# A change to a kernel

A Trainium2 kernel in raw Bass for eight cores. Each change is traced through the code before it is run; then its result is given, and at the end why.

## The inputs

From the reference program:

~~~python
kernel_name = 'mk_seq_preln_d1_jaxref_1024_3f63fe'
def setup_inputs(seed: int = 0):
    np.random.seed(seed)
    _w = jnp.asarray
    def _L0_attn_setup():
        import jax, jax.numpy as jnp
        import numpy as np
        N_HEAD = 16
        HEAD_DIM = 64
        N_LATENTS = N_HEAD // 2
        PAGE_SIZE = 16
        ROPE_THETA = 10000.0
        def _apply_rope(x, theta=ROPE_THETA):
            B, H, T, D = x.shape
            pos = jnp.arange(T, dtype=jnp.float32)
            freqs = 1.0 / theta ** (jnp.arange(0, D, 2, dtype=jnp.float32) / D)
            ang = pos[:, None] * freqs[None, :]
            cos, sin = (jnp.cos(ang), jnp.sin(ang))
            xr = x.reshape(B, H, T, D // 2, 2)
            x0, x1 = (xr[..., 0], xr[..., 1])
            out = jnp.stack([x0 * cos - x1 * sin, x0 * sin + x1 * cos], axis=-1)
            return out.reshape(B, H, T, D)
        key = jax.random.key(seed)
        ks = jax.random.split(key, 9)
        B, T, C, D = (1, 2048, 1024, HEAD_DIM)
        L = N_LATENTS
        x = jax.random.normal(ks[0], (B, T, C), dtype=jnp.float32)
        w = lambda k, shp: jax.random.normal(k, shp, dtype=jnp.float32) * 0.02
        return {'x': x, 'Wq': w(ks[1], (C, C)), 'Wk': w(ks[2], (C, C)), 'Wv': w(ks[3], (C, C)), 'lat_k': jax.random.normal(ks[4], (1, L, D), dtype=jnp.float32) / np.sqrt(D), 'lat_v': jax.random.normal(ks[5], (1, L, D), dtype=jnp.float32) / np.sqrt(D), 'W_lk': w(ks[6], (D, C)), 'W_lv': w(ks[7], (D, C)), 'W_out': w(ks[8], (C, C))}
    _L0_attn_in = _L0_attn_setup()
    def _L0_ffn_setup():
        import jax, jax.numpy as jnp
        import numpy as np
        E = 8
        TOP_K = 2
        D = 1024
        H = 2 * D
        key = jax.random.key(seed)
        k0, k1, k2, k3, k4 = jax.random.split(key, 5)
        scale = 0.02
        x = jax.random.normal(k0, (4, 2048, D), dtype=jnp.float32)
        Wg = jax.random.normal(k1, (D, E), dtype=jnp.float32) * scale
        W1 = jax.random.normal(k2, (E, D, H), dtype=jnp.float32) * scale
        W2 = jax.random.normal(k3, (E, D, H), dtype=jnp.float32) * scale
        W3 = jax.random.normal(k4, (E, H, D), dtype=jnp.float32) * scale
        return {'x': x, 'Wg': Wg, 'W1': W1, 'W2': W2, 'W3': W3}
    _L0_ffn_in = _L0_ffn_setup()
    _d = {
        "L0_attn_x": _L0_attn_in["x"],
        "L0_attn_Wq": _L0_attn_in["Wq"],
        "L0_attn_Wk": _L0_attn_in["Wk"],
        "L0_attn_Wv": _L0_attn_in["Wv"],
        "L0_attn_lat_k": _L0_attn_in["lat_k"],
        "L0_attn_lat_v": _L0_attn_in["lat_v"],
        "L0_attn_W_lk": _L0_attn_in["W_lk"],
        "L0_attn_W_lv": _L0_attn_in["W_lv"],
        "L0_attn_W_out": _L0_attn_in["W_out"],
        "L0_ffn_Wg": _L0_ffn_in["Wg"],
        "L0_ffn_W1": _L0_ffn_in["W1"],
        "L0_ffn_W2": _L0_ffn_in["W2"],
        "L0_ffn_W3": _L0_ffn_in["W3"],
    }
    _x0 = _d["L0_attn_x"]
    _d["L0_attn_x"] = jax.random.normal(jax.random.fold_in(jax.random.key(seed), 1), (2, 8192, 1024), dtype=_x0.dtype)
    del _x0
    return _d
~~~

## The kernel

This version passes the check below. Parts that the changes do not touch are left out, as marked.

~~~python
import numpy as np
import ml_dtypes
import concourse.bass as bass
import concourse.mybir as mybir
from concourse import bacc
from concourse.bass_utils import run_bass_kernel_spmd
F32 = mybir.dt.float32
BF16 = mybir.dt.bfloat16
I32 = mybir.dt.int32
U32 = mybir.dt.uint32
AF = mybir.ActivationFunctionType
ALU = mybir.AluOpType
AX = mybir.AxisListType
B = 2
DM = 1024
NCH = 8
NPAIR = 8
NLAT = 8
PAGE = 16
FFND = 2048
NEXP = 8
NFC = 16
EPS = 1e-5
SCALE = 0.125
T = 8192
TT = 512
OWN = 2048
NBLK = 16
NTILE = 4
NXT = 16
NXB = 4
NKV = 5
NPB = 3
NQS = 6
NAT = 11
NWR = 14
NPIECE = 24 * NEXP
UNITS = []
for i_ in range(NTILE):
    for p_ in range(NPAIR):
        for k_ in range(8 * (i_ + 1)):
            if p_ % 4 == 0 and k_ == 8 * i_ + 7:
                UNITS.append(("lat", i_, p_, 0))
            UNITS.append(("key", i_, p_, 2 * k_))
HALVES = [(0,) if x[0] == "lat" else (0, 1) for x in UNITS]
NUMBER = {x: n for n, x in enumerate(UNITS)}
KEYU = [n for n, x in enumerate(UNITS) if x[0] == "key"]
KEYN = {u: n for n, u in enumerate(KEYU)}
SEGS = [(i, p, j) for i in range(NTILE) for p in range(NPAIR) for j in range(2 * i + 2)]
SEGN = {x: n for n, x in enumerate(SEGS)}
MEANS = [(w, hf) for hf in range(2) for w in range(3)]
FIRST = [("XL", 0), ("WL", 0, 0), ("WL", 1, 0), ("XL", 1), ("XL", 2), ("WL", 2, 0), ("XL", 3),
         ("WL", 0, 1), ("WL", 1, 1), ("WL", 2, 1)]
NZF = 32
def first_col(u):
    kind, i, p, kb = UNITS[u]
    return 0 if kind == "lat" or kb < 16 * i else 128 * ((kb - 16 * i) // 4)
def seg_of(u):
    kind, i, p, kb = UNITS[u]
    return SEGN[i, p, kb // 8]
def reckon():
    job = {}
    def put(item, engine, ns, *after):
        job[item] = (engine, ns, after)
    frees = {}
    def fill(kind, key, ns, evac, evac_engine, evac_ns, *after, more=()):
        if ns > 900:
            put((kind, *key), "PE", ns / 2, *after)
            put((kind + "+", *key), "PE", ns / 2, ((kind, *key), 0))
            end = (kind + "+", *key)
        else:
            put((kind, *key), "PE", ns, *after)
            end = (kind, *key)
        put(evac, evac_engine, evac_ns, (end, 120), *more)
        frees[(kind, *key)] = evac
    land, landx = 3000, 15000
    for a in range(NXT):
# ... lines 78 to 80 left out
        for b in range(4):
            m = 4 * a + b
            put(("XS", m), "SP", 60, *([(("ST", m - (4 if m < 6 else 2)), 100)] if m >= 4 else []))
            put(("ST", m), "DVE", 1500, (("XS", m), land), *([(("RS", a - NXB), 100)] if a >= NXB else []))
        put(("CL", a), "SP", 120, *([(("KE", a - NXB, 3, 1), 100), (("QE", (a - NXB) // 4, 3, 1), 100)] if a >= NXB else []))
        put(("RS", a), "ACT", 600, (("ST", 4 * a + 3), 150), *([(("VE", a - NXB, 3, 1), 0)] if a >= NXB else []))
# ... lines 87 to 89 left out
    put(("LL",), "POOL", 4000, (("XL", 3), 3000))
    fill("LK", (), 300, ("LKE",), "DVE", 200, (("LL",), land))
    for hf in range(2):
        fill("LV", (hf,), 900, ("LVE", hf), "DVE", 900, (("LL",), land))
    for hf in range(2):
        for w in (0, 1, 2):
            fill("CM", (w, hf), 3000, ("CA", w, hf), "ACT", 650, (("WL", w, hf), 14000),
                 more=[(("CE", *MEANS[MEANS.index((w, hf)) - 1]), 0)] if (w, hf) != (0, 0) else [])
            put(("CE", w, hf), "DVE", 2250, (("CA", w, hf), 150))
    def kq(a, g):
        for s in range(2):
            fill("KP", (a, g, s), 1740, ("KE", a, g, s), "DVE", 1320 if s == 0 else 2200,
                 (("XL", a), landx), (("CE", 0, g // 2), 0), (("RBE", a), -1))
        put(("KS", a, g), "POOL", 2200, (("KE", a, g, 1), 100))
    def qq(i, g):
        for s in range(2):
            fill("QP", (i, g, s), 1740, ("QE", i, g, s), "DVE", 1320 if s == 0 else 2200,
                 (("XL", 4 * i + 3), landx), (("CE", 2, g // 2), 0), (("RBE", 4 * i + 3), -1))
        put(("QS", i, g), "POOL", 2200, (("QE", i, g, 1), 100))
    def vv(a, hf):
        for tb in range(4):
            engine, ns = ("ACT", 600) if a < 8 else ("DVE", 680)
            fill("VP", (a, tb, hf), 1740, ("VE", a, tb, hf), engine, ns,
                 (("XL", a), landx), (("CE", 1, hf), 0), (("RS", a), -1))
        put(("VS", a, hf), "POOL", 1100, (("VE", a, 3, hf), 100))
    for i in range(4):
        ts = [4 * i + n for n in range(4)]
        for a in ts:
            fill("RB", (a,), 900, ("RBE", a), "DVE", 1400, (("RS", a), 150), (("CL", a), land))
        for a in ts:
            kq(a, 0)
        qq(i, 0)
        for a in ts:
            vv(a, 0)
        for g in (1, 2):
            for a in ts:
                kq(a, g)
            qq(i, g)
        qq(i, 3)
        for a in ts:
            vv(a, 1)
            kq(a, 3)
    for n in range(NZF):
        put(("ZF", n), "SP", 60, ((("ZF", n - 1), 9000) if n else (FIRST[-1], 25000)))
    for s, (i, p, j) in enumerate(SEGS):
        old = []
        if s >= NKV:
            io, po, jo = SEGS[s - NKV]
            old = [(("A", NUMBER["key", io, po, 8 * jo + 6]), 0)]
        need = [(("KS", 2 * j + n, p // 2), 3000) for n in range(2)]
        need += [(("VS", 2 * j + n, p // 4), 3000) for n in range(2)]
        put(("SL", s), "SP", 120, *old, *need)
    for P in range(NTILE * NPAIR):
        i, p = divmod(P, NPAIR)
        old = []
        if P >= NQS:
            io, po = divmod(P - NQS, NPAIR)
            old = [(("S", NUMBER["key", io, po, 16 * io + 14]), 0)]
        put(("QL", P), "SP", 60, (("QS", i, p // 2), 3000), *old)
    before = [None, None]
    for u, (kind, i, p, kb) in enumerate(UNITS):
        n = TT - first_col(u)
        ns = 170 + 1.43 * n
        cost = [(("QL", 8 * i + x), land) for x in (range(p, p + 4) if kind == "lat" else [p])]
        if kind == "key":
            cost.append((("SL", seg_of(u)), 5500))
        else:
            cost.append((("LKE",), 0))
        for h in HALVES[u]:
            if before[h] is not None:
                cost.append((before[h], -1))
        if u:
            cost.append((("S", u - 1), 0))
        put(("S", u), "PE", len(HALVES[u]) * n * 0.42, *cost)
        for h in HALVES[u]:
            more = []
            if kind == "key" and KEYN[u] >= NPB:
                more = [(("A", KEYU[KEYN[u] - NPB]), 100)]
            put(("E", u, h), "ACT", ns, (("S", u), -1 if HALVES[u] == (0, 1) and h == 0 else 120), *more)
            before[h] = ("E", u, h)
            if kind == "key" and kb >= 16 * i:
                put(("M", u, h), "DVE", 250, (("E", u, h), 120))
        if kind == "key":
            after = [(("M" if kb >= 16 * i else "E", u, h), 120) for h in (0, 1)]
            P = 8 * i + p
            if KEYN[u]:
                after.append((("A", KEYU[KEYN[u] - 1]), 0))
            if kb == 0 and P:
                after.append((("AC", P - 1), 100))
            if kb == 16 * i + 14:
                after.append((("E", NUMBER["lat", i, 4 * (p // 4), 0], 0), 120))
                after += [(("LVE", 0), 0), (("LVE", 1), 0)]
            put(("A", u), "PE", 50 + 0.94 * n + (240 if kb == 16 * i + 14 else 0), *after)
            if kb == 16 * i + 14:
                put(("AC", P), "DVE", 950, (("A", u), 150))
                fill("N", (P,), 250, ("NM", P), "DVE", 690, (("AC", P), 100))
    for b in range(NBLK):
        i, tb = divmod(b, 4)
        put(("XR", b), "SP", 60, *([(("XM", b - 2), 0), (("X2S", b - 2), 4000)] if b >= 2 else [(("NM", 4), 0)]))
        for hf in range(2):
            fill("OP", (b, hf), 1740, ("OE", b, hf), "DVE", 700, (("WO",), 14000),
                 *[((("NM", 8 * i + p)), 120) for p in range(NPAIR)], more=[(("XR", b), land)])
        put(("XN", b), "DVE", 1700, (("OE", b, 1), 0))
        put(("X2S", b), "SP", 60, (("OE", b, 1), 150))
        put(("R2", b), "ACT", 600, (("XN", b), 150))
        put(("XM", b), "DVE", 800, (("R2", b), 150), *([(("SC", b - 2), 5000)] if b >= 2 else []))
        fill("TR", (b,), 480, ("TE", b), "DVE", 800, (("XM", b), 120))
        fill("LG", (b,), 450, ("TP", b), "DVE", 2500, (("TE", b), 120))
        put(("GE", b), "ACT", 250, (("TP", b), 150))
        fill("RK", (b,), 150, ("PO", b), "DVE", 4500, (("TP", b), 120), more=[(("GE", b), 150)])
        put(("SC", b), "POOL", 2500, (("PO", b), 150), (("ZF", NZF - 1), 10000))
    last = [((k, a, 3, 1), 0) for a in range(12, 16) for k in ("KP+", "VP+")] + [(("QP+", 3, 3, 1), 0)]
    for n in range(NWR):
        put(("PL", n), "POOL", 1100, *last)
    rank = {}
    for item in job:
        if job[item][0] == "PE":
            kind = item[0]
            rank[item] = (0 if kind == "S" else 1 if kind == "N" else 2 if kind == "A" else
                          3 if kind in ("OP", "OP+", "TR", "LG", "RK", "KP+", "QP+", "VP+", "CM+") else 4, len(rank))
    left = {x: len(job[x][2]) for x in job}
    then = {x: [] for x in job}
    for x in job:
        for y, lag in job[x][2]:
            then[y].append((x, lag))
    at = {x: 0.0 for x in job}
    ready = {e: [] for e in ("PE", "ACT", "DVE", "POOL", "SP")}
    order = {e: [] for e in ready}
    free = {e: 0.0 for e in ready}
    begun = {}
    events = [(0.0, 0, "", None)]
    count = 0
    bank = [None, None]
    fills = 0
    half = mode = None
    late = {"ST": 6000}
    number = {x: n for n, x in enumerate(job)}
    for x in job:
        if not left[x]:
            ready[job[x][0]].append(x)
    over = set()
    while events:
        now, _, what, x = heapq_pop(events)
        if what == "end":
            over.add(x)
            for b in range(2):
                if bank[b] == x:
                    bank[b] = None
            for y, lag in then[x]:
                if lag >= 0:
                    left[y] -= 1
                    at[y] = max(at[y], now + lag)
                    if not left[y]:
                        ready[job[y][0]].append(y)
                        count += 1
                        heapq_push(events, (at[y], count, "", None))
        elif what == "soon":
            for y, lag in then[x]:
                if lag < 0:
                    left[y] -= 1
                    at[y] = max(at[y], now)
                    if not left[y]:
                        ready[job[y][0]].append(y)
        for e in ready:
            if free[e] > now:
                continue
            best = None
            for x in ready[e]:
                if at[x] > now:
                    continue
                if e == "PE":
                    if x in frees and (bank[fills % 2] is not None or half):
                        continue
                    key = rank[x]
                else:
                    key = (at[x] + late.get(x[0], 0), number[x])
                if best is None or key < best[0]:
                    best = (key, x)
            if best is None:
                continue
            x = best[1]
            ready[e].remove(x)
            order[e].append(x)
            begun[x] = now
            ns = job[x][1]
            if e == "PE":
                now_mode = "S" if x[0] == "S" else "F"
                ns += 100 if now_mode != mode else 0
                mode = now_mode
            if x in frees:
                bank[fills % 2] = frees[x]
                fills += 1
                half = x[0] + "+" if (x[0] + "+", *x[1:]) in job else None
            elif half and x[0] == half:
                half = None
            free[e] = now + ns
            count += 1
            heapq_push(events, (now + ns, count, "end", x))
            count += 1
            heapq_push(events, (max(now, now + ns - 230), count, "soon", x))
    assert len(over) == len(job), [(x, [y for y, _ in job[x][2] if y not in over]) for x in job if x not in over and job[x][0] == "PE"][:12]
    return order, max(free.values()), begun
def heapq_push(heap, x):
    heap.append(x)
    n = len(heap) - 1
    while n and heap[(n - 1) // 2][:2] > heap[n][:2]:
        heap[n], heap[(n - 1) // 2] = heap[(n - 1) // 2], heap[n]
        n = (n - 1) // 2
def heapq_pop(heap):
    top = heap[0]
    x = heap.pop()
    if heap:
        heap[0] = x
        n = 0
        while True:
            m = 2 * n + 1
            if m >= len(heap):
                break
            if m + 1 < len(heap) and heap[m + 1][:2] < heap[m][:2]:
                m += 1
            if heap[n][:2] <= heap[m][:2]:
                break
            heap[n], heap[m] = heap[m], heap[n]
            n = m
    return top
def ge(eng, sem, value):
    if value > 0:
        eng.wait_ge(sem, value)
SEMS = (
    "ld_c ld_l ld_w0 ld_w1 ld_w2 ld_wo ld_q0 ld_q1 ld_q2 ld_q3 ld_q4 ld_q5 ld_s0 ld_s1 ld_r0 ld_r1 "
    "ld_s2 ld_s3 ld_x0 ld_x1 ld_x2 ld_x3 ld_t0 ld_t1 ld_t2 ld_t3 ld_kv0 ld_kv1 ld_kv2 ld_kv3 ld_kv4 "
    "st_k0 st_k1 st_v0 st_v1 st_z st_x0 st_x1 st_g0 st_g1 "
    "g_ms "
    "p_lk p_lv p_cm p_rb p_k p_q p_v p_s p_a p_n p_o p_t p_l p_r p_ct "
    "a_rate a_mean a_v a_exp a_rate2 a_gate a_x "
    "d_lk d_lv d_cm d_stat d_tab d_k d_q d_v d_mask d_acc d_nrm d_o d_st2 d_xn d_xt d_top d_pos d_m d_x "
    "ld_g0 ld_g1 ld_g2 st_y p_xt p_uv p_y p_yt a_si a_ye d_xe d_h d_yt "
    "ld_a0 ld_a1 g_y0 g_y1 d_sum st_o0 st_o1 "
)
def build_nc():
    nc = bacc.Bacc("TRN2", target_bir_lowering=False, dynamic_dma_scratch_size=8192)
    order, _, _ = reckon()
    nth = {}
    tally = {}
    for engine, items in order.items():
        for x in items:
            tally[engine, x[0]] = tally.get((engine, x[0]), 0) + 1
            nth[x] = tally[engine, x[0]]
    fills = [x for x in order["PE"] if x[0] in ("LK", "LV", "CM", "RB", "KP", "QP", "VP", "N", "OP", "TR", "LG", "RK")]
    bank_of = {x: n % 2 for n, x in enumerate(fills)}
    bank_before = {x: (fills[n - 2] if n >= 2 else None) for n, x in enumerate(fills)}
    sco = {}
    for x in order["PE"]:
        if x[0] == "S":
            for h in HALVES[x[1]]:
                sco[x[1], h] = len(sco) + 1
    slot_before = {}
    held = [None, None]
    for x in order["PE"]:
        if x[0] == "S":
            for h in HALVES[x[1]]:
                slot_before[x[1], h] = held[h]
                held[h] = ("E", x[1], h)
    rot = [x for x in order["DVE"] if x[0] in ("KE", "QE") and x[3] == 1]
    rot_n = {(("K" if x[0] == "KE" else "Q"), x[1], x[2]): n for n, x in enumerate(rot)}
    assert [("K" if x[0] == "KS" else "Q", x[1], x[2]) for x in order["POOL"] if x[0] in ("KS", "QS")] == list(rot_n)
    vst = [x[1:] for x in order["POOL"] if x[0] == "VS"]
    vst_n = {x: n for n, x in enumerate(vst)}
    def inp(name, shape, dt=F32):
        return nc.dram_tensor(name, shape, dt, kind="ExternalInput").ap()
    xt = inp("xt", [NXT, 128, NCH * TT])
    xr = inp("xr", [T, DM])
    wk = inp("wk", [128, NCH * DM])
    wq = inp("wq", [128, NCH * DM])
    wv = inp("wv", [128, NCH * DM])
    wo = inp("wo", [128, NCH * DM])
    wlk = inp("wlk", [64, DM])
    wlv = inp("wlv", [64, DM])
    latk = inp("latk", [64, NLAT])
    latv = inp("latv", [64, 32])
    wg = inp("wg", [128, NCH * NEXP])
    wuvy = inp("wuvy", [NPIECE, 128, 2048])
    tabs = inp("tabs", [NXT, 128, 2 * TT], BF16)
    masks = inp("masks", [128, 4, 128], BF16)
    cst = inp("cst", [128, 5, 128], BF16)
    csf = inp("csf", [128, 160])
    y_out = nc.dram_tensor("y_out", [OWN, DM], F32, kind="ExternalOutput").ap()
    k_scr = nc.dram_tensor("k_scr", [DM, T], BF16).ap()
    q_scr = nc.dram_tensor("q_scr", [DM, OWN], BF16).ap()
    v_scr = nc.dram_tensor("v_scr", [NPAIR, 128, T // 128 * 132], BF16).ap()
    x2_scr = nc.dram_tensor("x2_scr", [OWN, DM], F32).ap()
    g_scr = nc.dram_tensor("g_scr", [NEXP * OWN, DM], BF16).ap()
    y_scr = nc.dram_tensor("y_scr", [NEXP * OWN, DM], BF16).ap()
    S = {name: nc.alloc_semaphore(name) for name in SEMS.split()}
    W = [nc.alloc_semaphore(f"ld_p{n}") for n in range(NWR)]
    place = [8320]
    def sb(name, shape, dt, at=None):
        size = int(np.prod(shape[1:])) * (2 if dt == BF16 else 4)
        size = -(-size // 32) * 32
        off = place[0] if at is None else at
        if at is None:
            place[0] += size
        assert off + size <= 229344, (name, off + size)
        return nc.alloc_sbuf_tensor_at(name, shape, dt, offset=off)
# ... lines 394 to 403 left out
    wg_sb = sb("wg_sb", [128, NCH, NEXP], BF16)
    lk_sb = sb("lk_sb", [128, NPAIR, 32], BF16)
    lv_sb = sb("lv_sb", [128, NPAIR, 2, 66], BF16)
    posl = sb("posl", [128, NBLK, 2], I32)
# ... lines 408 to 442 left out
    wo_sb = sb("wo_sb", [128, NCH, DM], BF16)
    kseg = sb("kseg", [128, NKV, 1024], BF16)
    vseg = sb("vseg", [128, NKV, 8, 2, 66], BF16)
    xs0at = place[0]
    prob = sb("prob", [128, NPB, 2, 2, TT], BF16)
# ... lines 448 to 454 left out
    qsl = sb("qsl", [128, NQS, TT], BF16)
# ... lines 456 to 476 left out
    ps = [nc.alloc_psum_tensor(f"ps{n}", [128, 2, 512], F32) for n in range(4)]
    pS, pA, pF = ps[0:2], ps[2], ps[3]
    def fbank(x):
        return pF[:, bank_of[x], :]
    def second(x):
        return (x[0] + "+", *x[1:]) if (x[0] + "+", *x[1:]) in nth else x
    def sums(qt, hd):
        at = 66 * (2 * (qt % 2) + hd)
        return pA[:, qt // 2, at:at + 65]
    def cols(u):
        return slice(first_col(u), TT)
    with nc.Block() as blk:
        @blk.sync
        def _(sp):
# ... lines 491 to 493 left out
            for x in order["SP"]:
# ... lines 495 to 513 left out
                elif kind == "SL":
                    s = x[1]
                    i, p, j = SEGS[s]
                    if s >= NKV:
                        io, po, jo = SEGS[s - NKV]
                        sp.wait_ge(S["p_a"], nth["A", NUMBER["key", io, po, 8 * jo + 6]])
                    for n in (rot_n["K", 2 * j, p // 2], rot_n["K", 2 * j + 1, p // 2]):
                        sp.wait_ge(S[f"st_k{n % 2}"], 32 * (n // 2 + 1))
                    for n in (vst_n[2 * j, p // 4], vst_n[2 * j + 1, p // 4]):
                        sp.wait_ge(S[f"st_v{n % 2}"], 16 * (n // 2 + 1))
                    sp.dma_start(out=kseg[:, s % NKV, :], in_=k_scr[128 * p:128 * (p + 1), 1024 * j:1024 * (j + 1)]).then_inc(S[f"ld_kv{s % NKV}"], 16)
                    sp.dma_start(out=vseg[:, s % NKV, :, :, :].rearrange("p k h c -> p (k h c)"), in_=v_scr[p, :, 1056 * j:1056 * (j + 1)]).then_inc(S[f"ld_kv{s % NKV}"], 16)
                elif kind == "QL":
                    P = x[1]
                    i, p = divmod(P, NPAIR)
                    if P >= NQS:
                        io, po = divmod(P - NQS, NPAIR)
                        sp.wait_ge(S["p_s"], sco[NUMBER["key", io, po, 16 * io + 14], 1])
                    n = rot_n["Q", i, p // 2]
                    sp.wait_ge(S[f"st_k{n % 2}"], 32 * (n // 2 + 1))
                    sp.dma_start(out=qsl[:, P % NQS, :], in_=q_scr[128 * p:128 * (p + 1), TT * i:TT * (i + 1)]).then_inc(S[f"ld_q{P % NQS}"], 16)
                elif kind == "XR":
                    b = x[1]
                    if b >= 2:
                        sp.wait_ge(S["d_xn"], nth["XM", b - 2])
                        sp.wait_ge(S[f"st_x{b % 2}"], 16 * (b // 2))
                    else:
# ... lines 541 to 579 left out
        def _(g):
            g.memset(mean_b[:, :], 1.0 / DM).then_inc(S["g_ms"], 1)
            g.memset(lk_sb[:, :, :], 0.0).then_inc(S["g_ms"], 1)
            g.memset(lv_sb[:, :, :, :], 0.0)
            g.memset(vsb[:, :, :, :, :, :].rearrange("p a r k h c -> p (a r k h) c")[:, :, 64:66], 1.0).then_inc(S["g_ms"], 1)
            g.memset(selsum[:, :], 0.0).then_inc(S["g_ms"], 1)
            g.memset(zero[:, :], 0.0).then_inc(S["g_ms"], 1)
            def first_load(x):
                n = FIRST.index(x) - 2
                if n >= 0:
                    old = FIRST[n]
                    if old[0] == "XL":
                        g.wait_ge(S[f"ld_x{old[1]}"], 16)
                    else:
                        g.wait_ge(S[f"ld_w{old[1]}"], 16 * (old[2] + 1))
            with g.register("top") as bound:
                g.reg_mov(bound, NEXP * OWN - 1)
# ... lines 597 to 671 left out
        def _(pe):
            def bank_free(x):
                old = bank_before[x]
                if old is None:
                    return
                kind, key = old[0], old[1:]
                if kind == "LK":
                    pe.wait_ge(S["d_lk"], 1)
# ... lines 680 to 693 left out
                elif kind == "OP":
                    pe.wait_ge(S["d_o"], nth["OE", *key])
                elif kind == "TR":
                    pe.wait_ge(S["d_xt"], nth["TE", *key])
                elif kind == "LG":
                    pe.wait_ge(S["d_top"], nth["TP", *key])
                elif kind == "RK":
# ... lines 701 to 703 left out
            for x in order["PE"]:
# ... lines 705 to 716 left out
                elif kind == "LV":
                    for r in range(4):
                        m = pe.matmul(fbank(x)[32 * r:32 * (r + 1), :], latv_sb[0:64, :],
                                      wlv_sb[0:64, 512 * x[1]:512 * (x[1] + 1)], tile_position=(0, 32 * r))
                    m.then_inc(S["p_lv"], 1)
                elif kind in ("CM", "CM+"):
# ... lines 723 to 736 left out
                    m.then_inc(S["p_rb"], 1)
                elif kind in ("KP", "KP+"):
                    a, gq, s = x[1:]
                    first = ("KP", a, gq, s)
                    if kind == "KP":
                        pe.wait_ge(S["d_cm"], nth["CE", 0, gq // 2])
                        pe.wait_ge(S[f"ld_x{a % NXB}"], 16 * (a // NXB + 1))
                    for kc in half:
                        m = pe.matmul(fbank(first), wk_sb[:, kc, 256 * gq + 128 * s:256 * gq + 128 * (s + 1)], xb[:, a % NXB, kc, :],
                                      start=kc == 0, stop=kc == 7)
                    if kind == "KP+":
                        m.then_inc(S["p_k"], 1)
                elif kind in ("QP", "QP+"):
                    i, gq, s = x[1:]
                    first = ("QP", i, gq, s)
                    if kind == "QP":
                        pe.wait_ge(S["d_cm"], nth["CE", 2, gq // 2])
                        for n in range(4):
                            pe.wait_ge(S[f"ld_x{n}"], 16 * (i + 1))
                    for n in range(4):
                        if kind == "QP" and n >= 2 or kind == "QP+" and n < 2:
                            continue
                        for kc in range(NCH):
                            m = pe.matmul(fbank(first)[:, 128 * n:128 * (n + 1)], wq_sb[:, kc, 256 * gq + 128 * s:256 * gq + 128 * (s + 1)],
                                          xb[:, n, kc, 0:128], start=kc == 0, stop=kc == 7)
                    if kind == "QP+":
                        m.then_inc(S["p_q"], 1)
                elif kind in ("VP", "VP+"):
                    a, tb, hf = x[1:]
                    first = ("VP", a, tb, hf)
                    if kind == "VP":
                        pe.wait_ge(S["d_cm"], nth["CE", 1, hf])
                        pe.wait_ge(S[f"ld_x{a % NXB}"], 16 * (a // NXB + 1))
                    for kc in half:
                        m = pe.matmul(fbank(first), xb[:, a % NXB, kc, 128 * tb:128 * (tb + 1)], wv_sb[:, kc, 512 * hf:512 * (hf + 1)],
                                      start=kc == 0, stop=kc == 7)
                    if kind == "VP+":
                        m.then_inc(S["p_v"], 1)
                elif kind == "S":
                    u = x[1]
                    what, i, p, kb = UNITS[u]
                    if what == "lat":
                        for pr in range(p, p + 4):
                            P = 8 * i + pr
                            pe.wait_ge(S[f"ld_q{P % NQS}"], 16 * (P // NQS + 1))
                        pe.wait_ge(S["d_lk"], 1)
                    else:
                        P, s = 8 * i + p, seg_of(u)
                        pe.wait_ge(S[f"ld_q{P % NQS}"], 16 * (P // NQS + 1))
                        pe.wait_ge(S[f"ld_kv{s % NKV}"], 32 * (s // NKV + 1))
                    for h in HALVES[u]:
                        if slot_before[u, h] is not None:
                            pe.wait_ge(S["a_exp"], nth[slot_before[u, h]])
                        if what == "lat":
                            for r in range(4):
                                for hd in range(2):
                                    m = pe.matmul(pS[h][32 * r:32 * (r + 1), hd, :], lk_sb[64 * hd:64 * (hd + 1), p + r, :],
                                                  qsl[64 * hd:64 * (hd + 1), (8 * i + p + r) % NQS, :], tile_position=(64 * hd, 32 * r))
                        else:
                            k0 = 128 * ((kb + h) % 8)
                            for hd in range(2):
                                m = pe.matmul(pS[h][:, hd, cols(u)], kseg[64 * hd:64 * (hd + 1), s % NKV, k0:k0 + 128],
                                              qsl[64 * hd:64 * (hd + 1), P % NQS, cols(u)])
                        m.then_inc(S["p_s"], 1)
                elif kind == "A":
                    u = x[1]
                    what, i, p, kb = UNITS[u]
                    P, s, slot = 8 * i + p, seg_of(u), KEYN[u] % NPB
                    last = kb == 16 * i + 14
                    if kb == 0 and P:
                        pe.wait_ge(S["d_acc"], nth["AC", P - 1])
                    if last:
                        pe.wait_ge(S["a_exp"], nth["E", NUMBER["lat", i, 4 * (p // 4), 0], 0])
                        pe.wait_ge(S["d_lv"], 2)
                    for h in (0, 1):
                        if kb >= 16 * i:
                            pe.wait_ge(S["d_mask"], nth["M", u, h])
                        else:
                            pe.wait_ge(S["a_exp"], nth["E", u, h])
                        for hd in range(2):
                            for qt in range(first_col(u) // 128, 4):
                                m = pe.matmul(sums(qt, hd), prob[:, slot, h, hd, 128 * qt:128 * (qt + 1)], vseg[:, s % NKV, (kb + h) % 8, hd, 0:65],
                                              start=kb + h == 0 and hd == 0 and qt % 2 == 0, stop=False, skip_group_check=True)
                    if last:
                        for hd in range(2):
                            for qt in range(4):
                                m = pe.matmul(sums(qt, hd), plat[:, (2 * i + p // 4) % 2, hd, 128 * qt:128 * (qt + 1)], lv_sb[:, p, hd, 0:65],
                                              start=False, stop=True, skip_group_check=True)
                    m.then_inc(S["p_a"], 1)
                elif kind == "N":
                    P = x[1]
                    pe.wait_ge(S["d_acc"], nth["AC", P])
                    for qt in range(4):
                        m = pe.transpose(fbank(x).bitcast(BF16)[:, 128 * qt:128 * (qt + 1)],
                                         atq[:, P % 2, qt, :, :].rearrange("p h c -> p (h c)"), ident_b)
                    m.then_inc(S["p_n"], 1)
                elif kind in ("OP", "OP+"):
                    b, hf = x[1:]
                    i, tb = divmod(b, 4)
                    first = ("OP", b, hf)
                    if kind == "OP":
                        pe.wait_ge(S["ld_wo"], 16)
                        pe.wait_ge(S["d_nrm"], nth["NM", 8 * i + 7])
# ... lines 840 to 842 left out
                    if kind == "OP+":
                        m.then_inc(S["p_o"], 1)
                elif kind == "TR":
                    b = x[1]
                    pe.wait_ge(S["d_xn"], nth["XM", b])
                    for kc in range(NCH):
                        m = pe.transpose(fbank(x).bitcast(BF16)[:, 128 * kc:128 * (kc + 1)], xn2[:, b % 2, 128 * kc:128 * (kc + 1)], ident_b)
                    m.then_inc(S["p_t"], 1)
                elif kind == "LG":
                    pe.wait_ge(S["d_xt"], nth["TE", x[1]])
                    for kc in range(NCH):
                        m = pe.matmul(fbank(x)[:, 0:NEXP], xn2t[:, kc, :], wg_sb[:, kc, :], start=kc == 0, stop=kc == 7)
# ... lines 855 to 864 left out
            def rows_in(n):
                pe.wait_ge(S[f"ld_g{n % 3}"], 16 * (n // 3 + 1))
                if n >= 2:
                    pe.wait_ge(S["d_xe"], n - 1)
                for kc in range(NCH):
                    m = pe.transpose(ps[2][:, n % 2, :].bitcast(BF16)[:, 128 * kc:128 * (kc + 1)], xrow[:, n % 3, 128 * kc:128 * (kc + 1)], ident_b)
                m.then_inc(S["p_xt"], 1)
            def rows_out(y):
                pe.wait_ge(S["a_ye"], y + 1)
                if y >= 2:
                    pe.wait_ge(S["d_yt"], y - 1)
                for n in range(8):
                    m = pe.transpose(ps[3][:, y % 2, :].bitcast(BF16)[:, 128 * n:128 * (n + 1)],
                                     ytm[:, y % 3, n // 4, 128 * (n % 4):128 * (n % 4 + 1)], ident_b)
                m.then_inc(S["p_yt"], 1)
# ... lines 880 to 885 left out
            for e in range(NEXP):
# ... lines 887 to 889 left out
                for c in range(NFC):
                    piece = 24 * e + c
                    for h in range(2):
                        v = 32 * e + 2 * c + h
                        if h == 0:
                            pe.wait_ge(W[piece % NWR], 16 * (piece // NWR + 1))
                        if e and v == 32 * e:
                            pe.wait_ge(S["a_ye"], 16 * e - 1)
                        elif e and v == 32 * e + 1:
                            rows_out(16 * e - 1)
                            pe.wait_ge(S["d_yt"], 16 * e)
# ... lines 901 to 936 left out
        def _(a):
# ... lines 938 to 940 left out
            for x in order["ACT"]:
# ... lines 942 to 972 left out
                elif kind == "E":
                    u, h = x[1:]
                    what, i, p, kb = UNITS[u]
                    a.wait_ge(S["p_s"], sco[u, h])
                    if what == "lat":
                        if 2 * i + p // 4 >= 2:
                            a.wait_ge(S["p_a"], nth["A", NUMBER["key", i - 1, p + 3, 16 * (i - 1) + 14]])
                        out = plat[:, (2 * i + p // 4) % 2, :, :]
                    else:
                        if KEYN[u] >= NPB:
                            a.wait_ge(S["p_a"], nth["A", KEYU[KEYN[u] - NPB]])
                        out = prob[:, KEYN[u] % NPB, h, :, cols(u)]
                    a.activation(out, pS[h][:, :, cols(u)], AF.Exp, scale=SCALE).then_inc(S["a_exp"], 1)
                elif kind == "R2":
                    b = x[1]
                    a.wait_ge(S["d_st2"], nth["XN", b])
                    if b >= 2:
                        a.wait_ge(S["d_xn"], nth["XM", b - 2])
                    ge(a, S["a_rate2"], nth[x] - 1)
                    a.activation(rln2[:, :], mv2[:, b % 2, 1:2], AF.Ln, bias=eps_t).then_inc(S["a_x"], 1)
# ... lines 993 to 1011 left out
        def _(v):
# ... lines 1013 to 1015 left out
            for x in order["DVE"]:
                kind = x[0]
                if kind == "LKE":
                    v.wait_ge(S["p_lk"], 1)
                    v.tensor_copy(lk_sb[:, :, 0:8], fbank(("LK",))[:, 0:64].rearrange("p (r c) -> p r c", c=8)).then_inc(S["d_lk"], 1)
                elif kind == "LVE":
                    hf = x[1]
# ... lines 1023 to 1053 left out
                elif kind in ("KE", "QE"):
# ... lines 1055 to 1069 left out
                    if s == 0:
                        if n:
                            old = rot[n - 1]
                            v.wait_ge(S["d_k" if old[0] == "KE" else "d_q"], nth[old])
                        v.tensor_tensor(d1, got, co, ALU.mult)
                        v.tensor_tensor(d3, got, si, ALU.mult).then_inc(sem, 1)
# ... lines 1076 to 1093 left out
                elif kind == "M":
                    u, h = x[1:]
                    what, i, p, kb = UNITS[u]
                    v.wait_ge(S["a_exp"], nth["E", u, h])
                    c0 = first_col(u)
                    part = prob[:, KEYN[u] % NPB, h, :, c0:c0 + 128]
                    v.tensor_tensor(part, part, mask_sb[:, (kb + h) % 4, :].unsqueeze(1).broadcast_to([128, 2, 128]), ALU.mult).then_inc(S["d_mask"], 1)
                elif kind == "AC":
                    P = x[1]
                    i, p = divmod(P, NPAIR)
                    v.wait_ge(S["p_a"], nth["A", NUMBER["key", i, p, 16 * i + 14]])
                    if P >= 2:
                        v.wait_ge(S["p_n"], nth["N", P - 2])
# ... lines 1107 to 1112 left out
                elif kind == "NM":
                    P = x[1]
                    v.wait_ge(S["p_n"], nth["N", P])
                    if P >= NAT:
                        io, po = divmod(P - NAT, NPAIR)
                        v.wait_ge(S["p_o"], max(nth["OP+", 4 * io + n, hf] for n in range(4) for hf in range(2)))
                    v.tensor_copy(attnb[:, P % NAT, :], fbank(("N", P)).bitcast(BF16)[:, 0:TT]).then_inc(S["d_nrm"], 1)
                elif kind == "OE":
# ... lines 1121 to 1125 left out
                elif kind == "XN":
                    b = x[1]
                    v.wait_ge(S["d_o"], nth["OE", b, 1])
                    if b >= 2:
                        v.wait_ge(S["d_xn"], nth["XM", b - 2])
                    ge(v, S["d_st2"], nth[x] - 1)
                    v.bn_stats(st62[:, 0, :], x2[:, b % 2, 0:512])
# ... lines 1133 to 1136 left out
                elif kind == "XM":
# ... lines 1138 to 1140 left out
                    if b >= 2:
                        v.wait_ge(S[f"st_g{b % 2}"], 32 * (b // 2))
                        v.wait_ge(S["p_t"], nth["TR", b - 2])
                    v.tensor_scalar(xn2[:, b % 2, :], x2[:, b % 2, :], mv2[:, b % 2, 0:1], rate2[:, b % 2, 0:1],
                                    ALU.subtract, ALU.mult).then_inc(S["d_xn"], 1)
                elif kind == "TE":
                    b = x[1]
                    v.wait_ge(S["p_t"], nth["TR", b])
                    if b:
                        v.wait_ge(S["p_l"], nth["LG", b - 1])
                    v.tensor_copy(xn2t[:, :, :].rearrange("p c n -> p (c n)"), fbank(("TR", b)).bitcast(BF16)).then_inc(S["d_xt"], 1)
                elif kind == "TP":
                    b = x[1]
                    w = b % 2
                    v.wait_ge(S["p_l"], nth["LG", b])
                    if b >= 2:
                        v.wait_ge(S["d_pos"], nth["PO", b - 2])
                    v.tensor_copy(lgt[:, w, :], fbank(("LG", b))[:, 0:NEXP]).then_inc(S["d_x"], 1)
                    v.wait_ge(S["d_x"], done + 1)
                    v.max(top8[:, w, :], lgt[:, w, :]).then_inc(S["d_x"], 1)
# ... lines 1161 to 1216 left out
            def rows_in(n):
                t = n % 16
                v.wait_ge(S["p_xt"], n + 1)
                v.tensor_copy(xtm[:, :, :, 32 * t:32 * (t + 1)],
                              ps[2][:, n % 2, :].bitcast(BF16).rearrange("p (c j i) -> p c j i", c=NCH, j=4)).then_inc(S["d_xe"], 1)
            def rows_out(y):
                c, h = divmod(y % 16, 2)
                v.wait_ge(S["p_yt"], y + 1)
                if y % 16 == 0 and y:
                    v.wait_ge(S["st_y"], y)
                v.tensor_copy(ytok[:, 8 * h:8 * (h + 1), 128 * c:128 * (c + 1)],
                              ps[3][:, y % 2, :].bitcast(BF16).rearrange("p (n c) -> p n c", c=128)).then_inc(S["d_yt"], 1)
# ... lines 1229 to 1253 left out
def host_constants(q):
# ... lines 1255 to 1262 left out
    tabs = np.stack([np.tile(np.cos(ang), (4, 1)), np.tile(np.sin(ang), (4, 1))], axis=1).reshape(128, 2, NXT, TT)
# ... lines 1264 to 1281 left out
def by_partition(w):
    w = np.asarray(w, dtype=np.float32)
    return np.ascontiguousarray(w.reshape(-1, 128, w.shape[1]).transpose(1, 0, 2)).reshape(128, -1)
# ... lines 1285 to 1308 left out
        in_maps.append(dict(shared, xr=xp, xt=np.ascontiguousarray(xt).reshape(NXT, 128, NCH * TT),
                            tabs=tabs, masks=masks, cst=cst, csf=csf))
    return in_maps
def assemble(results):
    out = np.empty((B, T, DM), np.float32)
    for c in range(8):
        b, q = c // 4, c % 4
        y = np.asarray(results[c]["y_out"])
        for n in range(NBLK):
            out[b, 128 * (4 * n + q):128 * (4 * n + q + 1), :] = y[128 * n:128 * (n + 1)]
    return out
def kernel(L0_attn_x, L0_attn_Wq, L0_attn_Wk, L0_attn_Wv, L0_attn_lat_k,
           L0_attn_lat_v, L0_attn_W_lk, L0_attn_W_lv, L0_attn_W_out,
           L0_ffn_Wg, L0_ffn_W1, L0_ffn_W2, L0_ffn_W3):
    in_maps = make_in_maps(L0_attn_x, L0_attn_Wq, L0_attn_Wk, L0_attn_Wv, L0_attn_lat_k, L0_attn_lat_v,
                           L0_attn_W_lk, L0_attn_W_lv, L0_attn_W_out, L0_ffn_Wg, L0_ffn_W1, L0_ffn_W2, L0_ffn_W3)
    nc = build_nc()
    res = run_bass_kernel_spmd(nc, in_maps, core_ids=list(range(8)))
    return assemble(res.results)
~~~

## The check

Each version is built for the chip and then run in the instruction-level simulator with its race detector on. The run must end, and the outputs must be finite and agree with the reference within bounds. A version can fail by a data race, a semaphore race, a deadlock, NaN or inf, wrong values, a read of memory that it has not written, or a refusal by the build. The simulator fills memory that was never written with NaN and refuses most reads of bytes that still belong to an earlier tile. The race detector takes semaphore waits and drains, with what follows from them, as order. Queue order serves between TensorE's matmuls and transposes, except in the row-tile case below; on another engine it does not order a compute instruction's write after an earlier compute instruction's read, whatever the distance. It also counts as data races, when nothing orders them, two engines on one PSUM bank and 32-partition quadrant, reads included; two matmuls from different row tiles of one tiling mode into one bank and quadrant; and two Pool instructions in which different Q7 cores both read or both write the same 16 partitions, the cores being counted from each operand's start partition. A wait on an engine's compute instruction covers its earlier compute instructions. Most reads of SBUF or PSUM bytes last written under another tensor's name are refused, padding included.

## Change 1, to the kernel above

~~~diff
--- before.py
+++ after.py
@@ -144,7 +144,7 @@
         old = []
         if P >= NQS:
             io, po = divmod(P - NQS, NPAIR)
-            old = [(("S", NUMBER["key", io, po, 16 * io + 14]), 0)]
+            old = [(("S", NUMBER["key", io, po, 16 * io + 14], 1), 0)]
         put(("QL", P), "SP", 60, (("QS", i, p // 2), 3000), *old)
     before = [None, None]
     for u, (kind, i, p, kb) in enumerate(UNITS):
@@ -156,16 +156,17 @@
         else:
             cost.append((("LKE",), 0))
         for h in HALVES[u]:
-            if before[h] is not None:
-                cost.append((before[h], -1))
-        if u:
-            cost.append((("S", u - 1), 0))
-        put(("S", u), "PE", len(HALVES[u]) * n * 0.42, *cost)
+            more = [(before[h], -1)] if before[h] is not None else []
+            if h:
+                more.append((("S", u, 0), 0))
+            elif u:
+                more.append((("S", u - 1, HALVES[u - 1][-1]), 0))
+            put(("S", u, h), "PE", n * 0.42, *cost, *more)
         for h in HALVES[u]:
             more = []
             if kind == "key" and KEYN[u] >= NPB:
                 more = [(("A", KEYU[KEYN[u] - NPB]), 100)]
-            put(("E", u, h), "ACT", ns, (("S", u), -1 if HALVES[u] == (0, 1) and h == 0 else 120), *more)
+            put(("E", u, h), "ACT", ns, (("S", u, h), 120), *more)
             before[h] = ("E", u, h)
             if kind == "key" and kb >= 16 * i:
                 put(("M", u, h), "DVE", 250, (("E", u, h), 120))
@@ -193,7 +194,7 @@
         put(("X2S", b), "SP", 60, (("OE", b, 1), 150))
         put(("R2", b), "ACT", 600, (("XN", b), 150))
         put(("XM", b), "DVE", 800, (("R2", b), 150), *([(("SC", b - 2), 5000)] if b >= 2 else []))
-        fill("TR", (b,), 480, ("TE", b), "DVE", 800, (("XM", b), 120))
+        fill("TR", (b,), 480, ("TE", b), "DVE", 800, (("XM", b), 120), *([(("LG", b - 1), 0)] if b else []))
         fill("LG", (b,), 450, ("TP", b), "DVE", 2500, (("TE", b), 120))
         put(("GE", b), "ACT", 250, (("TP", b), 150))
         fill("RK", (b,), 150, ("PO", b), "DVE", 4500, (("TP", b), 120), more=[(("GE", b), 150)])
@@ -341,15 +342,14 @@
     sco = {}
     for x in order["PE"]:
         if x[0] == "S":
-            for h in HALVES[x[1]]:
-                sco[x[1], h] = len(sco) + 1
+            sco[x[1:]] = len(sco) + 1
     slot_before = {}
     held = [None, None]
     for x in order["PE"]:
         if x[0] == "S":
-            for h in HALVES[x[1]]:
-                slot_before[x[1], h] = held[h]
-                held[h] = ("E", x[1], h)
+            u, h = x[1:]
+            slot_before[u, h] = held[h]
+            held[h] = ("E", u, h)
     rot = [x for x in order["DVE"] if x[0] in ("KE", "QE") and x[3] == 1]
     rot_n = {(("K" if x[0] == "KE" else "Q"), x[1], x[2]): n for n, x in enumerate(rot)}
     assert [("K" if x[0] == "KS" else "Q", x[1], x[2]) for x in order["POOL"] if x[0] in ("KS", "QS")] == list(rot_n)
@@ -773,7 +773,7 @@
                     if kind == "VP+":
                         m.then_inc(S["p_v"], 1)
                 elif kind == "S":
-                    u = x[1]
+                    u, h = x[1:]
                     what, i, p, kb = UNITS[u]
                     if what == "lat":
                         for pr in range(p, p + 4):
@@ -784,20 +784,19 @@
                         P, s = 8 * i + p, seg_of(u)
                         pe.wait_ge(S[f"ld_q{P % NQS}"], 16 * (P // NQS + 1))
                         pe.wait_ge(S[f"ld_kv{s % NKV}"], 32 * (s // NKV + 1))
-                    for h in HALVES[u]:
-                        if slot_before[u, h] is not None:
-                            pe.wait_ge(S["a_exp"], nth[slot_before[u, h]])
-                        if what == "lat":
-                            for r in range(4):
-                                for hd in range(2):
-                                    m = pe.matmul(pS[h][32 * r:32 * (r + 1), hd, :], lk_sb[64 * hd:64 * (hd + 1), p + r, :],
-                                                  qsl[64 * hd:64 * (hd + 1), (8 * i + p + r) % NQS, :], tile_position=(64 * hd, 32 * r))
-                        else:
-                            k0 = 128 * ((kb + h) % 8)
+                    if slot_before[u, h] is not None:
+                        pe.wait_ge(S["a_exp"], nth[slot_before[u, h]])
+                    if what == "lat":
+                        for r in range(4):
                             for hd in range(2):
-                                m = pe.matmul(pS[h][:, hd, cols(u)], kseg[64 * hd:64 * (hd + 1), s % NKV, k0:k0 + 128],
-                                              qsl[64 * hd:64 * (hd + 1), P % NQS, cols(u)])
-                        m.then_inc(S["p_s"], 1)
+                                m = pe.matmul(pS[h][32 * r:32 * (r + 1), hd, :], lk_sb[64 * hd:64 * (hd + 1), p + r, :],
+                                              qsl[64 * hd:64 * (hd + 1), (8 * i + p + r) % NQS, :], tile_position=(64 * hd, 32 * r))
+                    else:
+                        k0 = 128 * ((kb + h) % 8)
+                        for hd in range(2):
+                            m = pe.matmul(pS[h][:, hd, cols(u)], kseg[64 * hd:64 * (hd + 1), s % NKV, k0:k0 + 128],
+                                          qsl[64 * hd:64 * (hd + 1), P % NQS, cols(u)])
+                    m.then_inc(S["p_s"], 1)
                 elif kind == "A":
                     u = x[1]
                     what, i, p, kb = UNITS[u]
~~~

### Trace

1. Hunks in order.
- QL's model entry names `("S", ..., 1)` instead of `("S", ...)`.
- The model's S job splits into `("S", u, h)`, each lasting `n * 0.42` and chained. E(u,h) follows S(u,h) with lag 120, where half 0 had -1.
- TR(b) gains a model predecessor LG(b-1).
- `sco` and `slot_before` are filled once per S item. They feed the `p_s` and `a_exp` values.
- The PE emitter unpacks `u, h`, drops the loop over HALVES, and repeats the `ld_q` and `ld_kv` waits for each half. It touches pS[0] and pS[1]. No buffer, shape or PSUM tensor changes.

2. Are all keys present? A key unit has halves (0,1), so S(u,0) and S(u,1) exist. A lat unit has only S(u,0). The chain for h=0 takes `HALVES[u - 1][-1]`, which is 0 after a lat and 1 after a key. For u=0, h=0 there is no predecessor. S(0,1) follows S(0,0). Unit 7 is lat (i=0, p=0, k=7): S(7,0) follows S(6,1), and S(8,0) follows S(7,0). S(8,1) follows S(8,0). QL names half 1 of a key unit, so it exists. The rank test uses `kind == "S"`, which still matches. The QL emitter already reads `sco[..., 1]`. Keys close.

3. `p_s` numbering: `sco[x[1:]] = len(sco) + 1` evaluates the right side first. It gives 1 for (0,0), 2 for (0,1), 13 and 14 for unit 6, 15 for lat unit 7, and 16 and 17 for unit 8. The emitter makes one `m.then_inc(S["p_s"], 1)` per item, in the same order. Only PE increments it, and the TensorE page says matmuls complete in program order. `a.wait_ge(S["p_s"], sco[u, h])` therefore counts exactly its own half.

4. pS reuse: can S overwrite scores still being read? S(0,0) and S(0,1) have no holder. S(1,0) waits for `nth` of E(0,0), and S(1,1) for E(0,1). Lat 7 takes pS[0] after E(6,0). S(8,0) waits for E(7,0), and S(8,1) waits for E(6,1), the last holder of pS[1]. The final unit follows the same pattern. `pe.wait_ge(S["a_exp"], nth[slot_before[u, h]])` is still emitted before the matmuls. ACT is an in-order queue and a wait covers its earlier instructions, so both the bank and the data are ordered.

5. What can now fall between the halves? A, N or a projection fill can sit between S(u,0) and S(u,1). These write pA (`ps[2]`) or pF (`ps[3]`), while S writes `ps[0:2]`. Row tiles: a key half writes `pS[h][:, hd, ...]` from rows 64*hd, so each head owns its own 2 KiB bank. Lat does the same with `tile_position=(64 * hd, 32 * r)`. No two row tiles of that mode meet in one bank. Each score matmul writes `ps[0:2]`, so its `first_mm` clears no partial sum in pA or pF.

6. Operand reuse. For s=5, kseg slot 0 is refilled after `p_a` reaches the last A of segment 0. That A waits for E of both halves (or M, which waits for E), and each E waits for its S. Both score reads and the PV reads are finished. For P=6, qsl slot 0 waits for the final half 1 of P=0. Lat(0,0) reads slots 0..3 and is chained before key k=7 of P=0, whose half 1 is later still. For P=7, slot 1 has key reads of P=1 later than that lat. Lat(0,4) reads pairs 4..7 in slots 4,5,0,1 and sits inside P=4. Reuse by P=10 waits for P=4's last half, which is after the lat. Closed.

7. prob: E(u,h) keeps `KEYN[u] >= NPB` waiting for A three key units back, before either half. A(u) still waits for `nth["E", u, h]` or `nth["M", u, h]` for h=0 and 1. Splitting S lets E(u,0) begin earlier, but the slot wait still precedes its write. plat reuse keeps its printed `p_a` wait.

8. Could the new order deadlock? The model places an item only after its predecessors have ended, or for lag -1 have begun. Emitted waits that are model edges thus point to earlier entries. S waits for loads (edges), for E of the previous holder (`before[h]`, an edge) and for `d_lk` (LKE; keys inherit nothing needed from it). E waits for S(u,h) and A, both edges. No cycle arises inside attention.

9. Waits without a direct edge matter because durations move the list. TE(b) waits for `p_l` of LG(b-1). If TR(b) preceded LG(b-1) on PE, the banks could close a cycle. The new edge `("LG", b - 1)` on TR(b) forbids that order. LG(b-1) depends on TE(b-1) and TR(b-1), so the edge goes backward in b and makes no cycle. LG lasts 450, below 900, so it has no "+" part and that key is its end.

10. TP(b) waits for PO(b-2), also on DVE. XM(b) has an edge to SC(b-2), which follows PO(b-2), and TP(b) descends from XM(b). Closed. R2(b) waits for XM(b-2). XR(b) carries that edge, and R2 descends from it through OE and XN. XM(b)'s wait for TR(b-2) is inherited through SC(b-2), PO, RK, TP, LG, TE and TR.

11. AC(P) waits for N(P-2) with no direct edge. N has rank 1 and becomes ready 100 after AC(P-2). A whole pair of at least eight key units passes before AC(P), so N would have to starve for many microseconds. That is unlikely, since fills free their banks in a few microseconds.

12. NM(11) waits for all `OP+` of blocks 0..3, also without an edge. If the model placed NM(11) before OE of those blocks, DVE would stall and the banks would lock. OP needs NM(0..7) and ranks below the projection fills, but runs when those await loads. By pair 11, three more pairs of 16 units each have passed. The split leaves total PE work nearly the same, apart from mode charges. The printed lines give no evidence that the order flips, but the full list cannot be computed by hand. This stays open as the main residual risk.

13. Pool order: the assertion compares KS/QS with rot. Each becomes available 100 after its DVE item, and DVE items end serially, so the oldest-ready choice keeps rot order. bank_free is partly left out and is driven by `nth` of unchanged kinds. No S item is a fill.

14. Forecast: the counts, slots and banks close. The riskiest new access is S(u,1) writing pS[1] after other PE work was inserted, closed by the `a_exp` wait on `slot_before[u, h]`. The possible failure is a schedule-dependent deadlock at an edge the model lacks, such as step 12. A pass is expected.

Verdict before the run: it passes the check (chance of passing: 82 in 100).

### Result

The version passed the check. It also gave the right result on a Trainium2 chip.

## Why change 1 passed

A near version deadlocked:

~~~text
DeadlockException: Deadlock detected!
simulate(): machine quiescent with 28 timeline(s) still parked — deadlock:
  core 0 I-2193: parked on SemWait { wait: SyncWait { sync_type: semaphore, id: 169, ant_name: Some("d_q"), wait_mode: sem_ge_imm, wait_value: Some(16), wait_reg: None }, receive_overhead_ns: 8 }
  core 0 I-41449: parked on SemWait { wait: SyncWait { sync_type: semaphore, id: 149, ant_name: Some("p_a"), wait_mode: sem_ge_imm, wait_value: Some(94), wait_reg: None }, receive_overhead_ns: 8 }
[cut]
~~~

From that version to this one:

~~~diff
--- before.py
+++ after.py
@@ -195,5 +195,5 @@
         put(("R2", b), "ACT", 600, (("XN", b), 150))
         put(("XM", b), "DVE", 800, (("R2", b), 150), *([(("SC", b - 2), 5000)] if b >= 2 else []))
-        fill("TR", (b,), 480, ("TE", b), "DVE", 800, (("XM", b), 120))
+        fill("TR", (b,), 480, ("TE", b), "DVE", 800, (("XM", b), 120), *([(("LG", b - 1), 0)] if b else []))
         fill("LG", (b,), 450, ("TP", b), "DVE", 2500, (("TE", b), 120))
         put(("GE", b), "ACT", 250, (("TP", b), 150))
~~~

The fragile place is an emitted DVE wait that reckon() did not model. TE(b) overwrites the single `xn2t`, so DVE issues `v.wait_ge(S["p_l"], nth["LG", b - 1])` first. Neither TR(b) nor TE(b) had an edge from LG(b-1) in the near version. The model could therefore put TR(b) ahead of LG(b-1) on PE.

With TR(b-1) and TR(b) in the two pF banks, TE(b-1) frees one. LG(b-1) is ready only 120 later, so another fill can take that bank. LG(b-1) then gets TR(b)'s bank and must wait for TE(b), while TE(b) waits for LG(b-1).

Adding `(("LG", b - 1), 0)` to TR(b) makes the list place LG(b-1) before TR(b), and so before TE(b).

The near run parks on `d_q` at 16 and `p_a` at 94. These are likely downstream queues starved by a stopped DVE and PE. The printed part names no `p_l` wait, so the exact pair and b are likely, not shown. That the TR line is the only difference pins the missing edge.

The deciding rule comes from the code: the lists are issued in order, so a wait must point at an item that the lists let finish first. The S split keeps its own safety through the `a_exp` wait on `nth[slot_before[u, h]]`.

The trace in hindsight. The forecast was right. Step 9 decided it: it named TE(b)'s `p_l` wait, the possible bank cycle and the edge that forbids it, which is the near version's only difference.

Step 8 is false in "E waits for S(u,h) and A, both edges". A lat E also waits on `nth["A", NUMBER["key", i - 1, p + 3, 16 * (i - 1) + 14]]`, and its `put` adds an A edge only for `kind == "key"`. That order is inherited: earlier key E items of the new i need the A three key units back, and the S chain orders them before the lat.

Step 12 is false where it says that OP "ranks below the projection fills": `rank` gives OP 3, and gives KP, QP and VP 4, and the smallest key is taken, so a ready OP goes before a new projection fill. That makes the feared late OP less likely. Step 1's "half 0 had -1" holds for key units only; a lat unit's E already had lag 120.

The pass settles the doubts of steps 11 and 12 for this list only. Step 13 rested partly on the left-out bank_free.

To carry over. When a change reshapes a modelled schedule whose order is then emitted as fixed queues, check that each emitted wait has a direct or inherited edge in the model, above all for an evacuation that holds one of two rotating PSUM banks and overwrites a single buffer.
